# A change to a kernel

A Trainium2 kernel in raw Bass. Each change is traced through the code before it is run; then its result is given, and at the end why.

## The inputs

From the reference program:

~~~python
kernel_name = 'mk_recurrent_d1_jaxref_r8_1667d9'
~~~

The reference program's inputs, by name, type and shape:

~~~text
L0_attn_hidden_states: float32 [2, 1024, 256]
L0_attn_in_proj_w: float32 [1344, 256]
L0_attn_conv_w: float32 [768, 4]
L0_attn_conv_b: float32 [768]
L0_attn_dt_bias: float32 [64]
L0_attn_A_log: float32 [64]
L0_attn_D: float32 [64]
L0_attn_norm_w: float32 [512]
L0_attn_out_proj_w: float32 [256, 512]
L0_ffn_router_w: float32 [256, 8]
L0_ffn_gate_w: float32 [8, 256, 512]
L0_ffn_up_w: float32 [8, 256, 512]
L0_ffn_down_w: float32 [8, 512, 256]
~~~

## The kernel

This version passes the check below. Parts that the changes do not touch are left out, as marked.

~~~python
from contextlib import ExitStack
import concourse.bass as bass
import numpy as np
from concourse import mybir
FP32 = mybir.dt.float32
I32 = mybir.dt.int32
U32 = mybir.dt.uint32
ALU = mybir.AluOpType
ACT = mybir.ActivationFunctionType
AX = mybir.AxisListType
P = 128
BATCH, SEQ, DM = 2, 1024, 256
DIN, HEADS, HD, NST, KC = 512, 64, 8, 128, 4
EXPERTS, DFF = 8, 512
EPS = 1e-5
TOK = BATCH * SEQ
TILES = TOK // P
TB = SEQ // P
GT = 4
GROUPS = TILES // GT
GW = GT * P
QB = TB // GT
DK = DM // P
# ... lines 24 to 32 stand in the diff
RW = HEADS + EXPERTS
XW = DM + 2
OW = DM + 1
# ... lines 36 to 61 stand in the diff
        lambda u: np.log1p(u) / u, LOG1P_DEGREE, domain=[0, 1])
    lead = cheb.convert(kind=np.polynomial.Polynomial, domain=[0, 1], window=[0, 1]).coef[-1]
    roots = [r for r in cheb.roots() if r.imag > 0]
    assert len(roots) == FACTORS and lead > 0
    return [(s ** 0.5, -s ** 0.5 * r.real, s * r.imag ** 2)
            for r, s in zip(roots, [lead] + [1.0] * (FACTORS - 1))]
# ... lines 68 to 75 stand in the diff
    for u in range(TB):
        t = first + u
        conv = []
        if u < GT or not last:
            blocks = ORDER[cut[u % GT]:cut[u % GT + 1]]
            conv = [("conv", t // GT + 1, i) for i in blocks] + [("flush", t // GT + 1, blocks[-1])]
        ahead = u + 1 < TB or not last
# ... lines 83 to 89 stand in the diff
        steps += [("tail", t - 1, 0)] * (u > 0)
# ... lines 91 to 97 stand in the diff
    out, place, a, d = [], {}, 3 * GROUPS, 0
    for kind, t, i in steps:
        place[kind, t, i] = (a, d)
        out.append((kind, t, i, a, d))
        a, d = a + CHUNKS[kind][0], d + CHUNKS[kind][1]
    return out, place, a, d
def mixer_moe_kernel(nc, x_in, w_main, w_dr, conv_c, head_v, norm_c, w_out, w_gate, w_up, w_down,
                     consts, out):
    STEPS, AT, A_END, D_END = schedule()
    FIRST = STEPS.index(("pair", 0, 0, *AT["pair", 0, 0]))
    A_P1 = 3 * GROUPS
# ... lines 109 to 114 stand in the diff
    o_tiles = o_dram[0:TOK, :].rearrange("(t p) d -> p t d", p=P)
    with ExitStack() as ctx:
        def sb(name, cols, dt=FP32):
            return ctx.enter_context(nc.sbuf_tensor(name, [P, cols], dt))
        def sem(name):
            return ctx.enter_context(nc.semaphore(name))
        CONST = sb("CONST", N_CONST * P)[:, :].rearrange("p (m t) -> p m t", m=N_CONST)
        W_MAIN = sb("W_MAIN", DK * 2 * (DIN + P))[:, :].rearrange("p (k n) -> p k n", k=DK)
        W_DR = sb("W_DR", DK * RW)[:, :].rearrange("p (k n) -> p k n", k=DK)
        CONVC = sb("CONVC", XB * 5)[:, :].rearrange("p (b j) -> p b j", j=5)
# ... lines 125 to 128 left out
        DT = sb("DT", TILES * HEADS)
# ... lines 130 to 134 left out
        EA = sb("EA", HEADS)
        ZERO = sb("ZERO", XW)[:, :]
        ARENA_COLS = 41740
        ARENA = sb("ARENA", ARENA_COLS)
# ... lines 139 to 142 left out
        def part(cols):
            at = place[0]
            place[0] += cols
            assert place[0] <= ARENA_COLS, place[0]
            return ARENA[:, at:at + cols]
# ... lines 148 to 150 left out
        CTERM = part(XB * (KC - 1)).rearrange("p (b j) -> p b j", b=XB)
        XBC, GATE = [], []
        for _ in range(2):
            XBC.append(part(XB * GW).rearrange("p (b t) -> p b t", b=XB))
            GATE.append(part(HB * GW).rearrange("p (b t) -> p b t", b=HB))
# ... lines 156 to 182 stand in the diff
        SPQ = part(FACTORS * GT * HEADS).rearrange("p (f c) -> p f c", f=FACTORS)
        SPB = part(FACTORS)
        place[0] = conv_end
        X = part(TILES * XW).rearrange("p (t d) -> p t d", d=XW)
        XN = X
# ... lines 188 to 208 left out
        FX = [part(XW) for _ in range(FXN)]
# ... lines 210 to 225 left out
        def sems(names):
            return [sem(n) for n in names.split()]
        a_written, a_moved, d_written, d_moved = sems("a_written a_moved d_written d_moved")
        dve_chain, sp_chain, spq_made, spb_made = sems("dve_chain sp_chain spq_made spb_made")
        x_loaded = [sem(f"x_loaded{g}") for g in range(GROUPS)]
        ident_in, consts_in, w_loaded, iota_made, zero_made, slots_zeroed = sems(
            "ident_in consts_in w_loaded iota_made zero_made slots_zeroed")
        var_ready, rstd_ready, xn_ready, xn_kept = sems("var_ready rstd_ready xn_ready xn_kept")
        abs_ready, u_ready, ea_ready, da_ready, sig_ready, hot_ready = sems(
            "abs_ready u_ready ea_ready da_ready sig_ready hot_ready")
        v_ready, routed, scattered, w_out_scaled, taps_halved = sems(
# ... lines 237 to 245 stand in the diff
        fx_loaded = [sem(f"fx_loaded{i}") for i in range(FXN)]
        fxt_full, fxt_ready, fg_full, fu_full, ft_ready, fa_ready, fh_ready, fht_full, fht_ready, fy_full = sems(
            "fxt_full fxt_ready fg_full fu_full ft_ready fa_ready fh_ready fht_full fht_ready fy_full")
        tz_ready, fy_ready, token_kept, prod_made, z_made = sems("tz_ready fy_ready token_kept prod_made z_made")
        rows_made, rn_var, rn_ready, z_stored = sems("rows_made rn_var rn_ready z_stored")
        zg_loaded = [sem(f"zg_loaded{i}") for i in range(FXN)]
        z_scattered = sems("z_scattered0 z_scattered1")
        block = ctx.enter_context(nc.Block())
# ... lines 254 to 267 stand in the diff
            return BD[n % RING_D]
        def a_of(kind, t, j=0):
            return AT[kind, t, 0][0] + j + 1
        def d_of(kind, t, j=0):
            return AT[kind, t, 0][1] + j + 1
        def conv_of(q, i):
            return AT["conv", q, i][1] + 1
# ... lines 275 to 281 left out
        def cols_of(t):
            return slice((t % GT) * P, (t % GT + 1) * P)
        def heads_of(ap, t, n=1):
            return ap[:, t * HEADS:(t + n) * HEADS]
        def load_expert(e):
            signal = expert_loaded[e]
            nc.sync.dma_start(WEXP[:, e, 0:DK * DFF].rearrange("p (k n) -> p k n", k=DK),
                            w_gate[e].rearrange("(k p) n -> p k n", p=P)).then_inc(signal, 16)
            nc.sync.dma_start(WEXP[:, e, DK * DFF:2 * DK * DFF].rearrange("p (k n) -> p k n", k=DK),
                            w_up[e].rearrange("(k p) n -> p k n", p=P)).then_inc(signal, 16)
            nc.sync.dma_start(WEXP[:, e, 2 * DK * DFF:].rearrange("p (k n) -> p k n", k=KF),
                            w_down[e].rearrange("(k p) n -> p k n", p=P)).then_inc(signal, 16)
        @block.sync
        def _(sp):
# ... lines 296 to 303 left out
            sp.dma_start(HEADV[:, :], head_v[0:1, :].to_broadcast([P, 3 * HEADS])).then_inc(consts_in, 16)
            for r in range(2):
                sp.dma_start(DPART[r * HEADS:(r + 1) * HEADS, :],
                             head_v[:, V_D:V_D + HEADS].rearrange("o h -> h o")).then_inc(consts_in, 16)
            sp.dma_start(CONVC, conv_c.rearrange("p (b j) -> p b j", j=KC + 1)).then_inc(consts_in, 16)
            sp.dma_start(NORMC[:, :], norm_c).then_inc(consts_in, 16)
            sp.dma_start(W_OUT, w_out.rearrange("(b p) n -> p b n", p=P)).then_inc(consts_in, 16)
            sp.dma_start(W_MAIN, w_main.rearrange("(k p) n -> p k n", p=P)).then_inc(w_loaded, 16)
            sp.wait_ge(zero_made, 1)
            for par, unused in enumerate((ZERO, ZERO1)):
                n = (NT + 1 - par) // 2
                sp.dma_start(xs_tiles[:, par::2, :], unused.unsqueeze(1).to_broadcast([P, n, XW])).then_inc(slots_zeroed, 16)
# ... lines 316 to 331 stand in the diff
            for e in range(EARLY):
                count_expert(e)
            for par in range(2):
                sp.wait_ge(o_stored[par], 16 * (TILES // 2))
            for e in range(EARLY, EXPERTS):
# ... lines 337 to 339 left out
            def load_x(k, slot):
                sp.wait_ge(fh_ready, k - (FXN - 1))
                sp.dma_start(FX[slot].unsqueeze(1), xs_tiles[:, bass.ds(k, 1), :]).then_inc(fx_loaded[slot], 16)
# ... lines 343 to 349 left out
            rows = TOK // GROUPS
# ... lines 351 to 354 left out
        def _(pool):
# ... lines 356 to 371 left out
            for g in range(GROUPS):
                pool.wait_ge(var_ready, g + 1)
                nc.gpsimd.tensor_tensor(out=RS[:, g * GT:(g + 1) * GT], in0=VE[:, g * GT:(g + 1) * GT],
                                        in1=MHALF[:, 0:GT], op=ALU.pow).then_inc(rstd_ready, 1)
            pool.wait_ge(routed, 1)
            pool.wait_ge(slots_zeroed, 32)
            pool.wait_ge(xn_kept, GROUPS)
            for t in range(TILES):
                pool.indirect_dma_start(
                    out=xs_dram, out_offset=bass.IndirectOffsetOnAxis(ap=POS[:, t:t + 1], axis=0),
                    in_=XN[:, t, :], in_offset=None).then_inc(scattered, 16)
# ... lines 383 to 412 stand in the diff
                        out=Y[par], in0=XBC[q % 2][:, 0:HB, cols_of(t)],
                        in1=ETS[par].unsqueeze(1).to_broadcast([P, HB, P]), op=ALU.mult).then_inc(y0_ready, 1)
                    if t > 0:
                        pool.wait_ge(d_moved, d_of("mid", t - 1, NEW))
                    if u == 0:
                        zero = ZERO[:, 0:DM].unsqueeze(1).to_broadcast([P, DIN // DM, DM])
                        nc.gpsimd.tensor_tensor(out=S1.rearrange("p (r d) -> p r d", d=DM), in0=zero, in1=zero,
                                                op=ALU.add).then_inc(s1_ready, 1)
# ... lines 421 to 456 left out
        def _(act):
            for g in range(GROUPS):
                par = g % 2
                for h in range(2):
# ... lines 461 to 463 left out
                    for c in range(2):
                        at = g * GW + (2 * h + c) * P
# ... lines 466 to 478 left out
            nc.scalar.activation(SIG.rearrange("p (t e) -> p t e", e=EXPERTS),
                                 DTR.rearrange("p (t c) -> p t c", c=RW)[:, :, HEADS:], ACT.Exp,
                                 scale=-1.0).then_inc(sig_ready, 1)
            def conv_tanh(q, i):
                blk, bank = i - HB, bank_of_d(AT["conv", q, i][1])
                act.wait_ge(taps_done, nth_acc(q, i))
                nc.scalar.activation(bank[:, :], XBC[q % 2][:, blk, :], ACT.Tanh).then_inc(tanh_done, 1)
            def softplus_squares(g):
                if g > 0:
                    act.wait_ge(sp_chain, (g - 1) * SP_OPS + FACTORS)
                for f in range(FACTORS):
                    ins = nc.scalar.activation(SPQ[:, f, :], heads_of(DA, g * GT, GT), ACT.Square,
                                               scale=FACTOR[f][0], bias=SPB[:, f:f + 1])
                ins.then_inc(spq_made, 1)
            def act_step(kind, t, i, a, d):
                par = t % 2
                if kind == "conv":
                    q, blk, bank = t, i - HB, bank_of_d(d)
# ... lines 497 to 501 left out
                    act.wait_ge(d_written, d + 1)
                    if i < HB:
                        nc.scalar.activation(GATE[q % 2][:, i, :], bank[:, :], ACT.Tanh, scale=0.5).then_inc(tanh_done, 1)
                    else:
                        ins = nc.scalar.activation(XBC[q % 2][:, blk, :], bank[:, :], ACT.Identity,
                                                   scale=CONVC[:, blk, KC - 1:KC], bias=CONVC[:, blk, KC:KC + 1])
                        if q % QB == 0:
                            ins = nc.scalar.activation(HIST[:, blk, :], bank[:, GW - (KC - 1):GW], ACT.Copy)
                        ins.then_inc(acc_made, 1)
                        if prev is not None:
                            conv_tanh(q, prev)
                if kind == "flush" and i >= HB:
# ... lines 514 to 552 stand in the diff
                if kind == "norm":
                    act.wait_ge(hg_ready, t + 1)
                    if t > 1:
                        act.wait_ge(a_moved, a_of("tail", t - 2))
                    nc.scalar.activation(SQ[par], HG[par], ACT.Square).then_inc(sq_made, 1)
                if kind == "tail":
                    act.wait_ge(a_written, a + 1)
                    if t > 1:
                        act.wait_ge(o_stored[par], 16 * (t // 2))
                    nc.scalar.activation(O[par], bank_of_a(a)[:, 0:OW], ACT.Copy).then_inc(a_moved, 1)
# ... lines 563 to 612 left out
        def _(pe):
# ... lines 614 to 631 left out
            def bank_a(n):
                pe.wait_ge(a_moved, n - RING_A + 1)
                return bank_of_a(n)
            def bank_d(n):
                if n >= RING_D:
                    pe.wait_ge(d_moved, n - RING_D + 1)
                return bank_of_d(n)
            def pe_step(kind, t, i, a, d):
                par, q, u = t % 2, t // GT, t % TB
                if kind == "rank":
# ... lines 642 to 644 left out
                    nc.tensor.matmul(bank[:, TE:2 * TE], lhsT=CONST[:, C_ONE, :], rhs=HOT, start=True,
                                     stop=True).then_inc(a_written, 1)
                if kind == "conv":
                    bank = bank_d(d)
                    for k in range(DK):
                        ins = nc.tensor.matmul(
                            bank[:, :], lhsT=W_MAIN[:, k, i * P:(i + 1) * P],
                            rhs=XNT[:, k, t * GW:(t + 1) * GW], start=(k == 0), stop=(k == DK - 1))
# ... lines 653 to 671 stand in the diff
                        ins = nc.tensor.transpose(bank[:, blk * P:(blk + 1) * P], XBC[q % 2][:, blk, cols_of(t)], ident())
# ... lines 673 to 698 stand in the diff
                        pe.wait_ge(s1_ready, t + 1)
                    else:
                        pe.wait_ge(d_moved, d_of("mid", t - 1, NEW))
                    for blk in range(HB):
                        ins = nc.tensor.matmul(bank[:, blk * P:(blk + 1) * P], lhsT=state[:, blk * P:(blk + 1) * P],
                                               rhs=XBC[q % 2][:, HB + 1, cols_of(t)], start=True, stop=True)
# ... lines 705 to 712 stand in the diff
                    if t == 0:
                        pe.wait_ge(w_out_scaled, 1)
                    pe.wait_ge(hg_ready, t + 1)
                    for blk in range(HB):
                        nc.tensor.matmul(bank[:, 0:DM], lhsT=HG[par][:, blk, :], rhs=W_OUT[:, blk, :],
                                         start=(blk == 0), stop=(blk == HB - 1))
                    pe.wait_ge(sq_made, t + 1)
# ... lines 720 to 722 left out
                    ins.then_inc(a_written, 1)
# ... lines 724 to 731 left out
            def turn(k, par, slot, loads):
# ... lines 733 to 766 left out
            with pe.Fori(0, (NT - 3) // FXN) as i:
                for j in range(FXN):
                    k, par, slot = i * FXN + (2 + j), j % 2, (3 + j) % FXN
# ... lines 770 to 781 left out
        def _(dve):
# ... lines 783 to 787 left out
            def tt(out, a, b, op):
                return nc.vector.tensor_tensor(out=out, in0=a, in1=b, op=op)
# ... lines 790 to 839 left out
            rank = AT["rank", 0, 0][0]
# ... lines 841 to 874 left out
            def softplus(g, k):
                dt, u = heads_of(DT, g * GT, GT), heads_of(DA, g * GT, GT)
                if k == 0:
                    dve.wait_ge(spq_made, g + 1)
                else:
                    dve.wait_ge(sp_chain, g * SP_OPS + k)
                if k < FACTORS:
                    ins = nc.vector.scalar_tensor_tensor(out=SPP, in0=SPQ[:, k, :], scalar=FACTOR[k][2],
                                                         in1=u if k == 0 else SPP, op0=ALU.add, op1=ALU.mult)
                else:
# ... lines 885 to 894 stand in the diff
                if n < SP_OPS:
                    softplus(0, n)
                elif n < SP_OPS + 2:
                    rates(n - SP_OPS)
# ... lines 899 to 909 left out
            def taps(q, i, d):
                blk, bank = i - HB, bank_of_d(d)
# ... lines 912 to 927 left out
            def conv_silu(q, i):
                bank = bank_of_d(AT["conv", q, i][1])
                dve.wait_ge(tanh_done, nth_tanh(q, i))
                if i < HB:
                    half, other, to = GATE[q % 2][:, i, :], bank[:, :], GATE[q % 2][:, i, :]
                else:
                    half, other, to = bank[:, :], XBC[q % 2][:, i - HB, :], XBC[q % 2][:, i - HB, :]
                nc.vector.scalar_tensor_tensor(out=to, in0=half, scalar=1.0, in1=other,
                                               op0=ALU.add, op1=ALU.mult).then_inc(d_moved, 1)
            def dve_step(kind, t, i, a, d):
# ... lines 938 to 947 left out
                if kind == "flush":
                    conv_silu(t, i)
                if kind == "head":
                    dve.wait_ge(d_written, d + 1)
# ... lines 952 to 1022 stand in the diff
                    tt(S, bank_of_d(d + NEW)[:, :], S1, ALU.add).then_inc(d_moved, 1)
                    dve.wait_ge(d_moved, d + NEW)
                    dve.wait_ge(d_moved, conv_of(q, HB - 1))
                    if t > 1:
                        dve.wait_ge(a_moved, a_of("tail", t - 2))
                        dve.wait_ge(sq_made, t - 1)
                    tt(HG[par], Y[par], GATE[q % 2][:, :, cols_of(t)], ALU.mult).then_inc(hg_ready, 1)
# ... lines 1030 to 1047 left out
            def expert_output(k, par):
                slot = k % FXN
# ... lines 1050 to 1067 left out
def kernel(**inputs):
# ... lines 1069 to 1076 left out
    conv = np.concatenate([get("L0_attn_conv_w"), get("L0_attn_conv_b")[:, None]], axis=1)
    conv = np.concatenate([by_p(conv[:DIN]), conv[DIN:]])
# ... lines 1079 to 1098 left out
~~~

## The check

Each version is built for the chip and then run in the instruction-level simulator with its race detector on. The run must end, and the outputs must be finite and agree with the reference within bounds. A version can fail by a data race, a semaphore race, a deadlock, NaN or inf, wrong values, a read of memory that it has not written, or a refusal by the build. The simulator fills memory that was never written with NaN and refuses most reads of bytes that still belong to an earlier tile.

## Change 1, to the kernel above

~~~diff
--- before.py
+++ after.py
@@ -24,9 +24,10 @@
 HB = DIN // P
 XB = HB + 2
 LEVELS = 7
-SUF, NEXT = LEVELS - 1, LEVELS
-SLOTS = NEXT + 1
+PAIRS = LEVELS // 2
+TOP, SUF = PAIRS, PAIRS + 1
 XSLOTS = SUF + 1
+RW_X = DIN + HEADS
 KF = DFF // P
 NT = TILES + EXPERTS - 1
 WE = DK * DFF * 2 + KF * DM
@@ -36,26 +37,30 @@
 ZW = OW + DM
 FXN = 4
 RING_A, RING_D = 3, 5
-C_ID, C_SUM, C_ONE, C_TRI, C_SHIFT = 0, 1, SLOTS + 1, SLOTS + 2, SLOTS + 3
-C_MASK = C_SHIFT + 1
-C_REACH = C_MASK + LEVELS - 1
-N_CONST = C_REACH + 4
+C_ID, C_SUM, C_ONE, C_TRI = 0, 1, XSLOTS + 1, XSLOTS + 2
+C_MASK = C_TRI + 1
+C_REACH = C_MASK + PAIRS + 1
+N_CONST = C_REACH + 5
 V_BIAS, V_ALOG, V_D = 0, HEADS, 2 * HEADS
 LOG1P_DEGREE = 8
 FACTORS = LOG1P_DEGREE // 2
+def times(lev, bit):
+    return [t for t in range(P) if (t >> lev) & 1 == bit]
 def constant_matrices():
     k, t = np.arange(P)[:, None], np.arange(P)[None, :]
-    mats = [k == t]
-    reach = []
-    for lev in range(1, LEVELS):
-        same = (k >> lev) == (t >> lev)
-        mats.append(same & np.where((t >> lev) & 1, k <= t, k > t))
-        reach.append((same & (k <= t))[:, (np.arange(P) >> lev) & 1 == 1])
-    mats += [k > t, k == t + 1, k >= 0 * t, k < t, t == k + 1]
-    for lev in range(1, LEVELS):
-        mats.append(((k >> lev) & 1 == 0) & ((t >> lev) & 1 == 1) & ((k >> lev + 1) == (t >> lev + 1)))
-    reach = np.concatenate([*reach, k <= t], axis=1)
-    mats += np.split(reach, 4, axis=1)
+    within, masks, reach = [], [], []
+    for j in range(PAIRS):
+        lev = np.repeat([2 * j, 2 * j + 1], P // 2)
+        source, target = (np.array(times(2 * j, bit) + times(2 * j + 1, bit)) for bit in (0, 1))
+        within.append((k >> lev == source >> lev) & (k > source))
+        masks.append((lev[:, None] == lev) & (source[:, None] >> lev + 1 == target >> lev + 1))
+    top = LEVELS - 1
+    within += [(k >> top == t >> top) & (k > t), k > t]
+    masks.append((k >> top == 0) & (t >> top == 1))
+    for lev in [*range(1, LEVELS), LEVELS, 0, 0]:
+        of = np.arange(P) if lev == LEVELS else np.array(times(lev, 1))
+        reach.append((k >> lev == of >> lev) & (k <= of))
+    mats = [k == t, *within, k >= 0 * t, k < t, *masks, *np.split(np.concatenate(reach, axis=1), 5, axis=1)]
     return np.stack([m.astype(np.float32) for m in mats], axis=1)
 def log1p_factors():
     cheb = np.polynomial.chebyshev.Chebyshev.interpolate(
@@ -68,8 +73,9 @@
 BLOCKS = HB + XB
 CUT = [0, 2, 5, 8]
 CHUNKS = {"rank": (1, 0), "conv": (0, 1), "flush": (0, 0), "pair": (3, 0), "head": (1, 1), "norm": (0, 0),
-          "mid": (0, 5), "turn": (2, 0), "tail": (1, 0)}
+          "sort": (0, 0), "mid": (0, PAIRS + 3), "turn": (1, 0), "tail": (1, 0)}
 ORDER = [*range(HB, BLOCKS), *range(HB)]
+SORT_AT = 2
 def steps_of(first, last):
     cut = CUT + [BLOCKS]
     steps = []
@@ -83,7 +89,10 @@
         if ahead:
             steps += [("pair", t + 1, 0)] * (u % 2) + [("head", t + 1, 0)]
         early = u + 1 < TB
-        steps += conv[:-1] * early + [("norm", t - 1, 0)] * (u > 0) + conv[-1:] * early + [("mid", t, 0)]
+        steps += conv[:-1] * early + [("norm", t - 1, 0)] * (u > 0) + conv[-1:] * early
+        if u % GT == SORT_AT and conv:
+            steps.append(("sort", t // GT + 1, 0))
+        steps.append(("mid", t, 0))
         if ahead:
             steps.append(("turn", t + 1, 0))
         steps += conv * (not early)
@@ -91,7 +100,8 @@
     return steps + [("norm", first + TB - 1, 0), ("tail", first + TB - 1, 0)]
 def schedule():
     first = [("conv", 0, i) for i in ORDER]
-    steps = first[:3] + [("rank", 0, 0)] + first[3:] + [("flush", 0, ORDER[-1]), ("pair", 0, 0), ("head", 0, 0),
+    steps = first[:3] + [("rank", 0, 0)] + first[3:8] + [("sort", 0, 0)] + first[8:] + [
+        ("flush", 0, ORDER[-1]), ("pair", 0, 0), ("head", 0, 0),
                                                         ("turn", 0, 0)]
     for b in range(BATCH):
         steps += steps_of(b * TB, b == BATCH - 1)
@@ -109,6 +119,7 @@
     FACTOR = [tuple(float(v) for v in f) for f in log1p_factors()]
     x_dram = x_in.rearrange("(t p) d -> p t d", p=P)
     xs_dram = nc.dram_tensor("x_by_expert", [NT * P, XW], FP32).ap()
+    xr_dram = nc.dram_tensor("source_rows", [TILES, P, RW_X], FP32).ap()
     z_dram = nc.dram_tensor("final_rows", [TOK + 2, DM], FP32).ap()
     o_dram = nc.dram_tensor("mixer_rows", [TOK + 2, ZW], FP32).ap()
     xs_tiles = xs_dram.rearrange("(t p) d -> p t d", p=P)
@@ -156,27 +167,24 @@
             if len(GATE) == 1:
                 part(max(0, FXN * XW + EARLY * WE - place[0]))
         conv_end = place[0]
-        XS = [part(XSLOTS * DIN).rearrange("p (l c) -> p l c", l=XSLOTS) for _ in range(2)]
-        E = part(SLOTS * P).rearrange("p (l c h) -> p l c h", l=SLOTS, c=2)
+        XS = [part(XSLOTS * RW_X).rearrange("p (l c) -> p l c", l=XSLOTS) for _ in range(2)]
+        E = part(XSLOTS * P).rearrange("p (l c h) -> p l c h", l=XSLOTS, c=2)
         ETOT = [part(P).rearrange("p (c h) -> p c h", c=2) for _ in range(2)]
         E2 = [part(XSLOTS * HEADS).rearrange("p (l h) -> p l h", l=XSLOTS) for _ in range(2)]
-        GM = [part((LEVELS - 1) * P).rearrange("p (l t) -> p l t", l=LEVELS - 1) for _ in range(2)]
-        GD = [part(2) for _ in range(2)]
-        GJUNK = part(2 * P)
+        GM = [part((PAIRS + 1) * P).rearrange("p (l t) -> p l t", l=PAIRS + 1) for _ in range(2)]
+        GD = [part(1) for _ in range(2)]
+        GJUNK = part(P)
+        BC = part(2 * PAIRS * GW).rearrange("p (w j c n) -> p w j c n", w=2, j=PAIRS, c=GT)
         W0 = [part(P) for _ in range(2)]
-        W1 = [part(P) for _ in range(2)]
-        ET = [part(DIN) for _ in range(2)]
-        ETN = [part(P) for _ in range(2)]
+        ET = [part((LEVELS + 2) * 64) for _ in range(4)]
         ETS = [part(P) for _ in range(2)]
-        DAR = [part(4 * HEADS).rearrange("p (c r h) -> p c r h", c=2, r=2) for _ in range(2)]
+        DAR = [part(2 * HEADS) for _ in range(2)]
         Y = [part(DIN).rearrange("p (b t) -> p b t", b=HB) for _ in range(2)]
-        PR = part(DIN // 2)
         HG = [part(DIN).rearrange("p (b t) -> p b t", b=HB) for _ in range(2)]
         SQ = [part(DIN).rearrange("p (b t) -> p b t", b=HB) for _ in range(2)]
         S = part(DIN)
         S1 = part(DIN)
         BT = [part(P) for _ in range(2)]
-        XT = [part(DIN) for _ in range(2)]
         O = [part(OW) for _ in range(2)]
         ZERO1 = part(XW)
         SPP = part(GT * HEADS)
@@ -237,9 +245,11 @@
             "v_ready routed scattered w_out_scaled taps_halved")
         acc_made, taps_done, tanh_done, carry_chain, conv_chain = sems(
             "acc_made taps_done tanh_done carry_chain conv_chain")
-        e2_ready, x_scaled, s1_ready, y0_ready = sems("e2_ready x_scaled s1_ready y0_ready")
-        gd_ready, w0_ready, w1_ready, hg_ready, sq_made, p_chain, y_chain = sems(
-            "gd_ready w0_ready w1_ready hg_ready sq_made p_chain y_chain")
+        e2_ready, x_scaled, s1_ready, y0_ready, bc_sorted, rows_out = sems(
+            "e2_ready x_scaled s1_ready y0_ready bc_sorted rows_out")
+        rows_in = sems("rows_in0 rows_in1")
+        gd_ready, w0_ready, hg_ready, sq_made, p_chain, y_chain = sems(
+            "gd_ready w0_ready hg_ready sq_made p_chain y_chain")
         o_stored = sems("o_stored0 o_stored1")
         expert_loaded = [sem(f"expert_loaded{e}") for e in range(EXPERTS)]
         experts_in = sem("experts_in")
@@ -254,14 +264,11 @@
         SP_OPS = FACTORS + 1
         def ident():
             return CONST[:, C_ID, :]
-        def odd(ap, lev):
+        def bit(ap, lev, value):
             m = 1 << lev
-            if len(ap.shape) == 2:
-                return ap.rearrange("p (q o m) -> p q o m", o=2, m=m)[:, :, 1, :]
-            return ap.rearrange("p b (q o m) -> p b q o m", o=2, m=m)[:, :, :, 1, :]
+            return ap.rearrange("p b (q o m) -> p b q o m", o=2, m=m)[:, :, :, value, :]
         BX, BG, BU, BH = ([BANKS[i], BANKS[4 + i]] for i in range(4))
-        Z_CHUNKS = (LEVELS - 1) // 2
-        OFF, NEW = Z_CHUNKS, Z_CHUNKS + 1
+        OFF, NEW = PAIRS + 1, PAIRS + 2
         def bank_of_a(n):
             return BA[n % RING_A]
         def bank_of_d(n):
@@ -316,16 +323,33 @@
             sp.dma_start(o_dram[0:TOK, OW:ZW], x_in).then_inc(rows_made, 16)
             sp.dma_start(o_dram[TOK:TOK + 2, 0:OW], ZERO[0:2, 0:OW]).then_inc(rows_made, 16)
             sp.dma_start(o_dram[TOK:TOK + 2, OW:ZW], ZERO[0:2, 0:DM]).then_inc(rows_made, 16)
-            for t in range(TILES):
-                sp.wait_ge(a_moved, a_of("tail", t))
-                sp.dma_start(o_tiles[:, t:t + 1, 0:OW], O[t % 2].unsqueeze(1)).then_inc(o_stored[t % 2], 16)
-                if t == TB + GT:
-                    sp.wait_ge(hg_ready, TB + GT)
-                    sp.wait_ge(scattered, 16 * TILES)
-                    for k in range(FXN):
-                        sp.dma_start(FX[k].unsqueeze(1), xs_tiles[:, k:k + 1, :]).then_inc(fx_loaded[k], 16)
+            def sort_rows(t):
+                par = t % 2
+                sp.wait_ge(a_moved, a_of("head", t))
+                sp.dma_start(xr_dram[t], XS[par][:, SUF, :]).then_inc(rows_out, 16)
+                sp.wait_ge(rows_out, 16 * (t + 1))
+                for j in range(PAIRS):
+                    if t > 1:
+                        sp.wait_ge(d_moved, d_of("mid", t - 2, 1 + j))
+                    for half in range(2):
+                        rows = xr_dram[t].rearrange("(q o m) c -> q o m c", o=2, m=1 << 2 * j + half)[:, 0, :, :]
+                        sp.dma_start(XS[par][half * 64:half * 64 + 64, j, :], rows).then_inc(rows_in[par], 16)
+            def sp_step(kind, t, i, a, d):
+                if kind == "head":
+                    sort_rows(t)
+                    if t == TB + GT + 1:
+                        sp.wait_ge(hg_ready, TB + GT)
+                        sp.wait_ge(scattered, 16 * TILES)
+                        for k in range(FXN):
+                            sp.dma_start(FX[k].unsqueeze(1), xs_tiles[:, k:k + 1, :]).then_inc(fx_loaded[k], 16)
                     for e in range(EARLY):
-                        load_expert(e)
+                        if min(TB + GT + 1 + e, TILES - 1) == t:
+                            load_expert(e)
+                if kind == "tail":
+                    sp.wait_ge(a_moved, a_of("tail", t))
+                    sp.dma_start(o_tiles[:, t:t + 1, 0:OW], O[t % 2].unsqueeze(1)).then_inc(o_stored[t % 2], 16)
+            for s in STEPS[FIRST:]:
+                sp_step(*s)
             def count_expert(e):
                 sp.wait_ge(expert_loaded[e], 3 * 16)
                 sp.sem_inc(experts_in, 1)
@@ -383,30 +407,40 @@
             pool.wait_ge(scattered, 16 * TILES)
             pool.wait_ge(da_ready, 1)
             def sources(t):
-                par = t % 2
+                par, first = t % 2, t - t % 2
                 if t > 1:
                     pool.wait_ge(x_scaled, (t - 1) * XSLOTS)
-                pool.wait_ge(a_moved, a_of("pair", t - par, 1))
+                def scaled(rows, out_slot, in_slot):
+                    nc.gpsimd.tensor_tensor(
+                        out=XS[par][rows, out_slot, 0:DIN].rearrange("p (a h) -> p a h", a=HD),
+                        in0=E2[par][rows, out_slot, :].unsqueeze(1).to_broadcast([rows.stop, HD, HEADS]),
+                        in1=XS[par][rows, in_slot, 0:DIN].rearrange("p (a h) -> p a h", a=HD),
+                        op=ALU.mult).then_inc(x_scaled, 1)
+                pool.wait_ge(a_moved, a_of("pair", first, 1))
                 nc.gpsimd.tensor_tensor(
-                    out=E2[par], in0=E[:, 0:XSLOTS, par, :],
-                    in1=heads_of(DT, t).unsqueeze(1).to_broadcast([P, XSLOTS, HEADS]), op=ALU.mult).then_inc(e2_ready, 1)
-                pool.wait_ge(e2_ready, t + 1)
+                    out=E2[par][:, TOP:, :], in0=E[:, TOP:, par, :],
+                    in1=heads_of(DT, t).unsqueeze(1).to_broadcast([P, 2, HEADS]), op=ALU.mult).then_inc(e2_ready, 1)
+                pool.wait_ge(e2_ready, 2 * t + 1)
                 pool.wait_ge(a_moved, a_of("head", t))
-                for slot in range(XSLOTS):
-                    if t > 1:
-                        chunk = slot // 2 if slot < SUF else NEW
-                        pool.wait_ge(d_moved, d_of("mid", t - 2, chunk))
-                    nc.gpsimd.tensor_tensor(
-                        out=XS[par][:, slot, :].rearrange("p (a h) -> p a h", a=HD),
-                        in0=E2[par][:, slot, :].unsqueeze(1).to_broadcast([P, HD, HEADS]),
-                        in1=XT[par].rearrange("p (a h) -> p a h", a=HD), op=ALU.mult).then_inc(x_scaled, 1)
+                if t > 1:
+                    pool.wait_ge(d_moved, d_of("mid", t - 2))
+                scaled(slice(0, 64), TOP, SUF)
+                pool.wait_ge(rows_in[par], 16 * 2 * PAIRS * (t // 2 + 1))
+                nc.gpsimd.tensor_tensor(
+                    out=E2[par][:, 0:PAIRS, :], in0=E[:, 0:PAIRS, par, :], in1=XS[par][:, 0:PAIRS, DIN:],
+                    op=ALU.mult).then_inc(e2_ready, 1)
+                pool.wait_ge(e2_ready, 2 * t + 2)
+                for j in range(PAIRS):
+                    scaled(slice(0, P), j, j)
+                pool.wait_ge(x_scaled, t * XSLOTS + 1)
+                scaled(slice(0, P), SUF, SUF)
             def pool_step(kind, t, i, a, d):
                 par = t % 2
                 if kind == "head" and t == 0:
                     sources(0)
                 if kind == "mid":
                     q, u = t // GT, t % TB
-                    pool.wait_ge(a_moved, a_of("turn", t, 1))
+                    pool.wait_ge(a_moved, a_of("turn", t))
                     if t > 1:
                         pool.wait_ge(hg_ready, t - 1)
                     nc.gpsimd.tensor_tensor(
@@ -514,39 +548,56 @@
                     conv_tanh(t, i)
                 if kind == "pair":
                     if t > 0:
-                        act.wait_ge(e2_ready, t)
-                        act.wait_ge(w1_ready, t)
-                    for j in range(2):
-                        act.wait_ge(a_written, a + j + 1)
-                        nc.scalar.activation(E[:, 4 * j:4 * j + 4, :, :],
-                                             bank_of_a(a + j)[:, :].rearrange("p (l c h) -> p l c h", c=2, h=HEADS),
-                                             ACT.Exp).then_inc(a_moved, 1)
-                    act.wait_ge(a_written, a + 3)
+                        act.wait_ge(e2_ready, 2 * t)
+                    act.wait_ge(a_written, a + 1)
+                    nc.scalar.activation(E[:, 0:4, :, :],
+                                         bank_of_a(a)[:, :].rearrange("p (l c h) -> p l c h", c=2, h=HEADS),
+                                         ACT.Exp).then_inc(a_moved, 1)
+                    act.wait_ge(a_written, a + 2)
+                    bank = bank_of_a(a + 1)
                     if t > 3:
                         act.wait_ge(s1_ready, t - 2)
-                    nc.scalar.activation(ETOT[t // 2 % 2], bank_of_a(a + 2)[:, 0:P].rearrange("p (c h) -> p c h", c=2),
-                                         ACT.Exp).then_inc(a_moved, 1)
+                        act.wait_ge(hg_ready, t - 2)
+                    nc.scalar.activation(E[:, SUF, :, :], bank[:, 0:P].rearrange("p (c h) -> p c h", c=2), ACT.Exp)
+                    nc.scalar.activation(ETOT[t // 2 % 2], bank[:, P:2 * P].rearrange("p (c h) -> p c h", c=2), ACT.Exp)
+                    def spread(columns, source):
+                        for c in range(2):
+                            for r in range(2):
+                                ins = nc.scalar.activation(ET[(t + c) % 4][r * HEADS:(r + 1) * HEADS, columns],
+                                                           source[c * HEADS:(c + 1) * HEADS, :], ACT.Exp)
+                        ins.then_inc(a_moved, 1)
+                    spread(slice(0, 64), bank[:, 2 * P:2 * P + 64])
+                    act.wait_ge(a_written, a + 3)
+                    spread(slice(64, 64 + DIN), bank_of_a(a + 2)[:, :])
+                if kind == "sort":
+                    q = t
+                    act.wait_ge(d_moved, conv_of(q, HB + 1 + HB))
+                    if q > 0:
+                        act.wait_ge(d_written, d_of("head", q * GT - 1))
+                    for w in range(2):
+                        for lev in range(2 * PAIRS):
+                            at = lev % 2 * 64
+                            ins = nc.scalar.activation(
+                                BC[:, w, lev // 2, :, at:at + 64].rearrange("p c (q m) -> p c q m", m=1 << lev),
+                                bit(XBC[q % 2][:, HB + w, :].rearrange("p (c n) -> p c n", c=GT), lev, w), ACT.Copy)
+                    ins.then_inc(bc_sorted, 1)
                 if kind == "head":
                     if t > 1:
-                        act.wait_ge(x_scaled, (t - 1) * XSLOTS)
+                        act.wait_ge(d_moved, d_of("mid", t - 2, NEW))
+                    nc.scalar.activation(XS[par][:, SUF, DIN:], heads_of(DT, t), ACT.Copy)
                     act.wait_ge(a_written, a + 1)
-                    nc.scalar.activation(XT[par], bank_of_a(a)[:, :], ACT.Copy).then_inc(a_moved, 1)
-                    act.wait_ge(gd_ready, 2 * t + 2)
+                    nc.scalar.activation(XS[par][:, SUF, 0:DIN], bank_of_a(a)[:, :], ACT.Copy).then_inc(a_moved, 1)
+                    act.wait_ge(gd_ready, t + 1)
                     if t > 1:
-                        act.wait_ge(a_moved, a_of("turn", t - 2, 1))
+                        act.wait_ge(a_moved, a_of("turn", t - 2))
                     nc.scalar.activation(W0[par].rearrange("p (r h) -> p r h", r=2),
                                          heads_of(DT, t).unsqueeze(1).to_broadcast([P, 2, HEADS]), ACT.Copy,
-                                         scale=GD[par][:, 0:1]).then_inc(w0_ready, 1)
+                                         scale=GD[par]).then_inc(w0_ready, 1)
                 if kind == "turn":
-                    if t > 1:
-                        act.wait_ge(hg_ready, t - 1)
                     act.wait_ge(a_written, a + 1)
-                    nc.scalar.activation(ET[par], bank_of_a(a)[:, :], ACT.Exp).then_inc(a_moved, 1)
-                    act.wait_ge(a_written, a + 2)
-                    bank = bank_of_a(a + 1)
+                    bank = bank_of_a(a)
                     nc.scalar.activation(BT[par], bank[:, 0:P], ACT.Copy)
-                    nc.scalar.activation(ETN[par], bank[:, P:2 * P], ACT.Copy)
-                    nc.scalar.activation(ETS[par], bank[:, 2 * P:3 * P], ACT.Identity,
+                    nc.scalar.activation(ETS[par], bank[:, P:2 * P], ACT.Identity,
                                          bias=DPART[:, 0:1]).then_inc(a_moved, 1)
                     if t % GT == 0 and t + GT < TILES:
                         softplus_squares(t // GT + 1)
@@ -653,19 +704,27 @@
                     ins.then_inc(d_written, 1)
                 if kind == "pair":
                     pe.wait_ge(da_ready, t // 2 + 1)
-                    da = DAR[t // 2 % 2][:, :, 0, :]
-                    for j in range(2):
-                        bank = bank_a(a + j)
-                        for slot in range(4 * j, 4 * j + 4):
-                            ins = nc.tensor.matmul(bank[:, (slot % 4) * P:(slot % 4 + 1) * P],
-                                                   lhsT=CONST[:, C_SUM + slot, :], rhs=da, start=True, stop=True)
-                        ins.then_inc(a_written, 1)
-                    nc.tensor.matmul(bank_a(a + 2)[:, 0:P], lhsT=CONST[:, C_ONE, :], rhs=da, start=True,
-                                     stop=True).then_inc(a_written, 1)
+                    da = DAR[t // 2 % 2]
+                    def sums(bank, at, stationary, moving, cols):
+                        return nc.tensor.matmul(bank[:, at:at + cols], lhsT=stationary, rhs=moving, start=True, stop=True)
+                    bank = bank_a(a)
+                    for slot in range(4):
+                        ins = sums(bank, slot * P, CONST[:, C_SUM + slot, :], da, P)
+                    ins.then_inc(a_written, 1)
+                    bank = bank_a(a + 1)
+                    sums(bank, 0, CONST[:, C_SUM + SUF, :], da, P)
+                    sums(bank, P, CONST[:, C_ONE, :], da, P)
+                    sums(bank, 2 * P, da, CONST[:, C_REACH + 4, 0:64], 64).then_inc(a_written, 1)
+                    sums(bank_a(a + 2), 0, da, CONST[:, C_REACH:C_REACH + 4, :].rearrange("p m t -> p (m t)"),
+                         4 * P).then_inc(a_written, 1)
                 if kind == "head":
                     pe.wait_ge(d_moved, conv_of(q, BLOCKS - 1))
+                    pe.wait_ge(bc_sorted, q + 1)
                     bank = bank_d(d)
-                    nc.tensor.matmul(bank[:, 0:P], lhsT=XBC[q % 2][:, HB, cols_of(t)],
+                    for j in range(PAIRS):
+                        nc.tensor.matmul(bank[:, j * P:(j + 1) * P], lhsT=BC[:, 0, j, t % GT, :],
+                                         rhs=BC[:, 1, j, t % GT, :], start=True, stop=True)
+                    nc.tensor.matmul(bank[:, PAIRS * P:], lhsT=XBC[q % 2][:, HB, cols_of(t)],
                                      rhs=XBC[q % 2][:, HB + 1, cols_of(t)], start=True, stop=True).then_inc(d_written, 1)
                     bank = bank_a(a)
                     for blk in range(HB):
@@ -673,26 +732,26 @@
                     ins.then_inc(a_written, 1)
                 if kind == "turn":
                     bank = bank_a(a)
-                    nc.tensor.matmul(bank[:, :], lhsT=DAR[t // 2 % 2][:, par, :, :].rearrange("p r h -> p (r h)"),
-                                     rhs=CONST[:, C_REACH:C_REACH + 4, :].rearrange("p m t -> p (m t)"),
-                                     start=True, stop=True).then_inc(a_written, 1)
-                    bank = bank_a(a + 1)
                     nc.tensor.transpose(bank[:, 0:P], XBC[q % 2][:, HB, cols_of(t)], ident())
-                    pe.wait_ge(w1_ready, t + 1)
-                    nc.tensor.transpose(bank[:, P:2 * P], W1[par], ident())
                     pe.wait_ge(w0_ready, t + 1)
-                    nc.tensor.transpose(bank[:, 2 * P:3 * P], W0[par], ident()).then_inc(a_written, 1)
+                    nc.tensor.transpose(bank[:, P:2 * P], W0[par], ident()).then_inc(a_written, 1)
                 if kind == "mid":
-                    for lev in range(1, LEVELS):
-                        if lev % 2 == 1:
-                            bank = bank_d(d + lev // 2)
-                        pe.wait_ge(x_scaled, t * XSLOTS + lev)
+                    pe.wait_ge(d_moved, d_of("head", t))
+                    bank = bank_d(d)
+                    pe.wait_ge(x_scaled, t * XSLOTS + 1)
+                    for blk in range(HB):
+                        ins = nc.tensor.matmul(bank[:, blk * 64:(blk + 1) * 64],
+                                               lhsT=XS[par][0:64, TOP, blk * P:(blk + 1) * P],
+                                               rhs=GM[par][0:64, TOP, 64:], start=True, stop=True)
+                    ins.then_inc(d_written, 1)
+                    for j in range(PAIRS):
+                        bank = bank_d(d + 1 + j)
+                        pe.wait_ge(x_scaled, t * XSLOTS + 2 + j)
                         for blk in range(HB):
-                            at = ((lev - 1) % 2) * HB * 64 + blk * 64
-                            ins = nc.tensor.matmul(bank[:, at:at + 64], lhsT=XS[par][:, lev - 1, blk * P:(blk + 1) * P],
-                                                   rhs=odd(GM[par][:, lev - 1, :], lev), start=True, stop=True)
-                        if lev % 2 == 0:
-                            ins.then_inc(d_written, 1)
+                            ins = nc.tensor.matmul(bank[:, blk * P:(blk + 1) * P],
+                                                   lhsT=XS[par][:, j, blk * P:(blk + 1) * P],
+                                                   rhs=GM[par][:, j, :], start=True, stop=True)
+                        ins.then_inc(d_written, 1)
                     bank = bank_d(d + OFF)
                     state = S1 if u == 0 else S
                     if u == 0:
@@ -705,8 +764,8 @@
                     ins.then_inc(d_written, 1)
                     bank = bank_d(d + NEW)
                     pe.wait_ge(x_scaled, (t + 1) * XSLOTS)
-                    pe.wait_ge(a_moved, a_of("turn", t, 1))
-                    nc.tensor.matmul(bank[:, :], lhsT=BT[par], rhs=XS[par][:, SUF, :], start=True,
+                    pe.wait_ge(a_moved, a_of("turn", t))
+                    nc.tensor.matmul(bank[:, :], lhsT=BT[par], rhs=XS[par][:, SUF, 0:DIN], start=True,
                                      stop=True).then_inc(d_written, 1)
                 if kind == "tail":
                     bank = bank_a(a)
@@ -885,10 +944,9 @@
                     ins = nc.vector.scalar_tensor_tensor(out=dt, in0=dt, scalar=0.0, in1=SPP, op0=ALU.max, op1=ALU.add)
                 ins.then_inc(sp_chain, 1)
             def rates(n):
-                twice = [P, 2, 2, HEADS]
                 dve.wait_ge(sp_chain, (n // 2 + 1) * SP_OPS)
-                tt(DAR[n % 2], heads_of(DT, 2 * n, 2).rearrange("p (c h) -> p c h", c=2).unsqueeze(2).to_broadcast(twice),
-                   EA[:, :].unsqueeze(1).unsqueeze(1).to_broadcast(twice), ALU.mult).then_inc(da_ready, 1)
+                tt(DAR[n % 2].rearrange("p (c h) -> p c h", c=2), heads_of(DT, 2 * n, 2).rearrange("p (c h) -> p c h", c=2),
+                   EA[:, :].unsqueeze(1).to_broadcast([P, 2, HEADS]), ALU.mult).then_inc(da_ready, 1)
             def first_softplus(n):
                 if n == 0:
                     dve.wait_ge(ea_ready, 2)
@@ -952,71 +1010,65 @@
                     bank = bank_of_d(d)
                     if t > 1:
                         dve.wait_ge(w0_ready, t - 1)
-                    for j, m in enumerate((C_ID, C_SHIFT)):
-                        nc.vector.tensor_tensor_reduce(
-                            out=GJUNK[:, j * P:(j + 1) * P], in0=bank[:, 0:P], in1=CONST[:, m, :], scale=1.0, scalar=0.0,
-                            op0=ALU.mult, op1=ALU.add, accum_out=GD[par][:, j:j + 1]).then_inc(gd_ready, 1)
-                    tt(GM[par], bank[:, 0:P].unsqueeze(1).to_broadcast([P, LEVELS - 1, P]),
-                       CONST[:, C_MASK:C_MASK + LEVELS - 1, :], ALU.mult).then_inc(d_moved, 1)
-                    dve.wait_ge(gd_ready, (t + 1) * 2)
-                    dve.wait_ge(a_moved, a_of("pair", t - par, 1))
-                    nc.vector.scalar_tensor_tensor(
-                        out=W1[par].rearrange("p (r h) -> p r h", r=2),
-                        in0=E[:, NEXT, par, :].unsqueeze(1).to_broadcast([P, 2, HEADS]), scalar=GD[par][:, 1:2],
-                        in1=heads_of(DT, t).unsqueeze(1).to_broadcast([P, 2, HEADS]),
-                        op0=ALU.mult, op1=ALU.mult).then_inc(w1_ready, 1)
+                    nc.vector.tensor_tensor_reduce(
+                        out=GJUNK, in0=bank[:, PAIRS * P:], in1=ident(), scale=1.0, scalar=0.0,
+                        op0=ALU.mult, op1=ALU.add, accum_out=GD[par]).then_inc(gd_ready, 1)
+                    tt(GM[par], bank[:, :].rearrange("p (l t) -> p l t", l=PAIRS + 1),
+                       CONST[:, C_MASK:C_MASK + PAIRS + 1, :], ALU.mult).then_inc(d_moved, 1)
                 if kind == "mid":
-                    dve.wait_ge(a_moved, a_of("turn", t, 1))
-                    def z_of(lev):
-                        at = ((lev - 1) % 2) * HB * 64
-                        return bank_of_d(d + (lev - 1) // 2)[:, at:at + HB * 64].rearrange("p (b n) -> p b n", b=HB)
-                    def scale(lev):
-                        if lev == 0:
-                            pairs = XBC[q % 2][:, 0:HB, cols_of(t)].rearrange("p b (q o) -> p b q o", o=2)[:, :, :, 0]
-                            decay = ETN[par].rearrange("p (q o) -> p q o", o=2)[:, :, 0]
-                            tt(PR.rearrange("p (b q) -> p b q", b=HB), pairs,
-                               decay.unsqueeze(1).to_broadcast([P, HB, 64]), ALU.mult).then_inc(p_chain, 1)
-                            return
-                        if lev % 2 == 1:
-                            dve.wait_ge(d_written, d + lev // 2 + 1)
-                        z = z_of(lev)
-                        tt(z, z, ET[par][:, (lev - 1) * 64:lev * 64].unsqueeze(1).to_broadcast([P, HB, 64]),
+                    dve.wait_ge(a_moved, a_of("turn", t))
+                    def z_of(c):
+                        n = P if c else 64
+                        return bank_of_d(d + c)[:, 0:HB * n].rearrange("p (b n) -> p b n", b=HB)
+                    def scale(c):
+                        dve.wait_ge(d_written, d + c + 1)
+                        z, at = z_of(c), (c - 1) * P if c else (LEVELS - 1) * 64
+                        n = z.shape[2]
+                        tt(z, z, ET[t % 4][:, at:at + n].unsqueeze(1).to_broadcast([P, HB, n]),
                            ALU.mult).then_inc(p_chain, 1)
                     def add(lev):
-                        dve.wait_ge(p_chain, t * P_TILE + lev + 1)
-                        if lev == 0:
+                        c = 0 if lev == LEVELS - 1 else 1 + lev // 2
+                        dve.wait_ge(p_chain, t * P_TILE + c + 1)
+                        if c == 0:
                             dve.wait_ge(y0_ready, t + 1)
-                        elif lev % 2 == 1:
-                            dve.wait_ge(y_chain, t * Y_TILE + lev // 2 + 1)
-                        if lev > 2 and lev % 2 == 1:
-                            dve.wait_ge(d_moved, d + lev // 2)
-                        m = 1 << lev
-                        y = odd(Y[par], lev)
-                        of = PR.rearrange("p (b n) -> p b n", b=HB) if lev == 0 else z_of(lev)
-                        ins = tt(y, y, of.rearrange("p b (q m) -> p b q m", m=m), ALU.add)
-                        if lev % 2 == 0 and lev > 0:
-                            ins.then_inc(d_moved, 1)
-                            dve.wait_ge(d_moved, d + lev // 2)
+                        elif lev % 2 == 0:
+                            dve.wait_ge(d_moved, d + c)
                         else:
-                            ins.then_inc(y_chain, 1)
-                            dve.wait_ge(y_chain, t * Y_TILE + (lev + 1) // 2 + 1)
-                    P_TILE, Y_TILE = LEVELS + 1, (LEVELS + 1) // 2
-                    scale(0)
-                    for lev in range(1, LEVELS):
-                        scale(lev)
-                        add(lev - 1)
+                            dve.wait_ge(y_chain, t * PAIRS + c)
+                        at = lev % 2 * 64 if c else 0
+                        y = bit(Y[par], lev, 1)
+                        ins = tt(y, y, z_of(c)[:, :, at:at + 64].rearrange("p b (q m) -> p b q m", m=1 << lev), ALU.add)
+                        ins.then_inc(d_moved if c == 0 or lev % 2 else y_chain, 1)
+                    def extra(k):
                         later = t // GT + 1
                         if later < GROUPS:
-                            if t % GT == 0 and lev <= SP_OPS:
-                                softplus(later, lev - 1)
-                            if t % 2 == 1 and lev == LEVELS - 1:
+                            if t % GT == 0:
+                                softplus(later, k)
+                            if t % 2 == 1 and k == SP_OPS - 1:
                                 rates(2 * later + t % GT // 2)
+                    P_TILE = PAIRS + 2
+                    scale(0)
+                    scale(1)
+                    add(LEVELS - 1)
+                    extra(0)
+                    add(0)
+                    scale(2)
+                    add(1)
+                    extra(1)
+                    add(2)
+                    scale(3)
+                    add(3)
+                    extra(2)
+                    add(4)
+                    extra(3)
                     dve.wait_ge(d_written, d + OFF + 1)
                     z = bank_of_d(d + OFF)[:, :].rearrange("p (b t) -> p b t", b=HB)
-                    tt(z, z, ET[par][:, (LEVELS - 1) * 64:].unsqueeze(1).to_broadcast([P, HB, P]),
+                    tt(z, z, ET[t % 4][:, LEVELS * 64:].unsqueeze(1).to_broadcast([P, HB, P]),
                        ALU.mult).then_inc(p_chain, 1)
-                    add(LEVELS - 1)
+                    add(LEVELS - 2)
+                    extra(4)
                     dve.wait_ge(p_chain, (t + 1) * P_TILE)
+                    dve.wait_ge(d_moved, d + OFF)
                     tt(Y[par], Y[par], z, ALU.add).then_inc(d_moved, 1)
                     dve.wait_ge(d_written, d + NEW + 1)
                     dve.wait_ge(s1_ready, t + 1)
~~~

### Trace

1. The hunks in order.
- Constants: PAIRS=3, TOP=3, SUF=4, XSLOTS=5, RW_X=576, C_ONE=6, C_TRI=7, C_MASK=8, C_REACH=12, N_CONST=17; new matrices.
- Schedule: "sort" is added, "mid" has 6 D chunks, "turn" has 1 A chunk.
- DRAM: `xr_dram` is added.
- Arena: XS, E, GM and ET are resized, BC is new, and W1, ETN, PR and XT go.
- Semaphores: `bc_sorted`, `rows_out` and `rows_in` come, `w1_ready` goes. `odd` becomes `bit`; OFF=4, NEW=5.
- Sync queue: `sort_rows` and `sp_step`.
- Pool: `sources` is rewritten.
- ACT: pair, sort, head and turn. PE: pair, head, turn and mid. DVE: `rates`, head and mid.

2. Do the constants fit their indices? `mats` holds 1 identity, 5 `within`, 2, 4 masks and 5 reach pieces, 17 in all. Reach has 6×64 + 128 + 64 + 64 = 640 = 5×128 columns. ET takes level 0 from `C_REACH + 4` at 0:64, levels 1 to 6 at 64:448, and the whole-tile row at 448:576. `scale(0)` uses 384, `scale(c)` uses (c-1)*128, and the offset uses 448. All three match.

3. Space. BC adds 3072 columns and ET 1280. XS loses 1408, E 384, E2 256, GM 512, XT 1024, and W1, ETN, PR and DAR 256 each, with 130 from GD and GJUNK. The net change is 386 columns fewer.

4. Does the D ring of 5 hold a mid of 6 chunks? Chunk 5 reuses chunk 0's bank and needs `d_moved` at d+1. `add(6)` supplies that, depending only on chunk 0. Then `add(1)`, `add(3)`, `add(5)`, the Y add and the S add give d+2 to d+6. In tile t, `p_chain` reaches 5t+1 to 5t+5 and `y_chain` 3t+1 to 3t+3, and every wait in `add` names one of those values. The removed level-0 work leaves no orphan wait.

5. Does sort hang or overwrite BC? For later groups it follows u%4==2, whose blocks are 9, 0, 1 and a flush, so B and C (8 and 9) have been scheduled. For group 0 it follows conv 1. The tanh for block 9 is partly governed by left-out lines. Before overwriting BC, ACT waits `d_of("head", q*GT - 1)`: for q=1 this is head 3, the old group's last reader. Head 4 waits `bc_sorted` at 2, so BC is ordered in both directions.

6. Pair: can ET or E be overwritten early? Pair 4 writes ET[0] and ET[1], last read in mids 0 and 1; `hg_ready` at 2 says those are done. E waits `e2_ready` at 2t, two increments per tile. ACT's new early copy of `heads_of(DT, t)` follows pair's `a_written`, which PE gives after `da_ready`, hence after softplus for that group. These are closed.

7. The row sorting semaphores. Each tile sends 6 DMAs of 16 to `rows_in[par]`; pool waits 96, 96, 192, 192, and finally 768 for t=14 and 15. The next tile of that parity loads only after `d_moved` of mid t-2, itself downstream of pool's wait. `rows_out` is awaited after each store. The Trainium skill's DMA page says only the full count means that all the data landed; both waits use full counts.

8. Does in-place SUF scaling disturb the store? Pool scales it after `rows_in` is complete, which follows `rows_out`. TOP's read is covered by `x_scaled` at 5t+1. ACT refills SUF for t=2 only after mid 0's NEW. Steady state is ordered.

9. What did the XS bytes hold before tile 0? XS is the first allocation after `conv_end = place[0]`. Later come `place[0] = conv_end`, `X = part(TILES * XW)` and `XN = X`. So X covers columns 0 to 4128 of that region (16×258). XS[0] now covers 0 to 2880, and its SUF slot covers 4×576 = 2304 to 2880, which lies on X tiles 8 to 11.

10. X's last reader is pool's scatter: `in_=XN[:, t, :]` with `.then_inc(scattered, 16)`, 16 times. Pool waits `scattered` at 256 before its first `sources`. In the old version pool alone wrote XS, so that wait protected X; XT, written by ACT, lay far past X. The new writers are ACT and the sync queue.

11. Does ACT reach head 0 only after the scatter? At t=0 the guard `if t > 1` is skipped and `nc.scalar.activation(XS[par][:, SUF, DIN:], heads_of(DT, t), ACT.Copy)` goes ahead; columns 2816 to 2880 lie in X tiles 10 and 11. Next, `XS[par][:, SUF, 0:DIN]` waits `a_written` only. Backward from there: pair 0 needs PE and `da_ready`; `da_ready` comes from `rates`, which waits `sp_chain`; head 0 needs conv's `d_moved` and `bc_sorted`. Pair 0 has no `e2_ready` wait, since `t > 0` is false. None of these printed edges passes through `scattered`. The rank result feeds `routed`, which only permits the scatter to start and does not show that it ended.

12. Does the sync queue close it? `sort_rows(0)` waits `a_moved` of head 0 and `rows_out`, skips the `d_moved` wait, and writes XS[0] slots 0 to 2 (columns 0 to 1728, X tiles 0 to 6). For t=1, XS[1] slots 0 to 2 start at 2880 and cover X through 4128. The queue's printed `scattered` wait comes only at `t == TB + GT + 1`, tile 13. Pool's own wait cannot hold back ACT or this queue. Some ACT and DVE lines that might carry a `scattered` wait are left out; no printed line supplies one.

13. Remaining operands. Mid's TOP matmuls use 64 rows on both sides; output widths of 64 and 128 stay in one bank, as do head's four 128-column products. The sorted load pairs a [q, m, 576] source with a [64, 576] destination; counts agree, but shape acceptance is not shown. ACT moves 64 partitions between halves in `spread`, starting at 0 or 64; the Trainium skill does not say that this is refused.

14. Forecast: tile 0's ACT write and sorted-row DMAs into XS overlap XN while the scatter's reads are unordered with them. This is met at the first head, before any value could be compared, and a race detector needs only the missing order. The chief doubt is a `scattered` wait in left-out code; a shape refusal by the build is a smaller possibility.

Verdict before the run: it fails with a data race (chance of passing: 23 in 100).

### Result

The version failed with a data race.

~~~text
RaceCondition: Single-core race (core 0)
WRITE(ARENA) without proper synchronization with prior op READ(ARENA) that updates scattered to 176, but this WRITE only waited on scattered >= 0. The prior op is SDMA packets on SWDGE queue 0 (qPoolDynamic) engines 0,1,2,3,4,5,6,7,8,9,10,11,12,13,14,15 (#10 on engine 0).
Prior Instruction I-456 :  PL DMACopy out=[dt.float32@x_by_expert_set:[[258, 2944], [1, 258]]] in=[dt.float32@ARENA_set+21020:[[41740, 128], [1, 258]], dt.uint32@POS_set+10:[[16, 128], [1, 1]], R[Pool_last_index_454]] queue=qPoolDynamic mode=Copy oob_is_err=True cce_op=AluOpType.bypass single_packet=False ant_dge_precooked=False  update:S[scattered]+=16
Current Instruction I-1171 : ACT Activation out=[dt.float32@ARENA_set+21256:[[41740, 128], [1, 64]]] in=[dt.float32@DT_set:[[1024, 128], [1, 64]], 0, 1, 0] func=ActivationFunctionType.Copy 
~~~

## Trying a fix

Step 11 found it: I-1171 is head 0's `DT` copy at column 21256, inside X tile 10 (21020 to 21278), which scatter #10 still reads; its count is `scattered` 176. ACT needs 256 before that copy; `a_moved` then carries the order to the sync queue.

~~~diff
--- before.py
+++ after.py
@@ -585,4 +585,6 @@
                     if t > 1:
                         act.wait_ge(d_moved, d_of("mid", t - 2, NEW))
+                    if t == 0:
+                        act.wait_ge(scattered, 16 * TILES)
                     nc.scalar.activation(XS[par][:, SUF, DIN:], heads_of(DT, t), ACT.Copy)
                     act.wait_ge(a_written, a + 1)
~~~

ACT then writes XS only after all 16 scatters, and sorted-row loads follow through `a_moved` of head 0. Pair 0 already needs the rank bank released, so a deadlock through routing looks unlikely, though routing lines are left out. No count or space changes. The main doubt is a second fault, in later row sorting or values, that this stop at tile 0 hid. Chance of passing: 80 in 100.

The patched version passed the check.

The run confirms that the single wait closes the race and that no deadlock or second fault follows in the simulator; the patched version was not run on a chip. It cures the fault at head 0, giving up the overlap of that copy with the scatters. "still reads" is more than the message gives: it reports a missing order, not a read in flight. The forecast that a deadlock was unlikely rested in part on routing lines that are left out; only the run settles it.

## Why change 1 failed

Before the change only pool wrote XS, after its own `pool.wait_ge(scattered, 16 * TILES)`, and XT, which ACT filled, lay outside X. A wait on pool's queue orders another queue only where that queue waits, directly or through others, for something that pool signals afterwards; the message shows that ACT's write at head 0 had no such order.

The rule is the code's aliasing plus the Trainium skill's DMA page: only the full completion count means that all the data landed. A chip could be harmed too: a row still being read would be scattered with DT values in it. Whether the timing would actually meet is not run.

The trace in hindsight. Steps 9 to 11 decided it, and the runs bear them out.

Step 4 has two slips. "depending only on chunk 0" is wrong: `scale(1)`, which waits for chunk 1's `d_written`, precedes `add(LEVELS - 1)` on the same queue, and that add also waits `y0_ready`. "every wait in `add` names one of those values" misses that same `y0_ready` wait. Neither changes the finding.

Steps 5, 11 and 12 leaned in part on left-out lines. The first result settles that no earlier `scattered` wait orders ACT, and that the build accepts step 13's shapes. The patched version's pass shows that the sync queue needs no `scattered` wait of its own at `sort_rows(0)`: it waits for `a_moved` of head 0, which now comes after ACT's wait.

To carry over. When a change moves the writing of an aliased buffer to another engine or to a DMA queue, check that the new writer, and not just the old one, is ordered after every read of the earlier tenant, above all on first trips where guards such as `if t > 1` are skipped.
